# A change to a kernel

A Trainium2 kernel in raw Bass. Each change is traced through the code before it is run; then its result is given, and at the end why.

## The inputs

The reference program's inputs, by name, type and shape:

~~~text
x: float32 [8, 128, 512]
ctx_4096: float32 [8, 128, 512]
mask_1x1xSxS2_bk0: bool [1, 1, 128, 128]
mask_Bx1x4096_ff1: float32 [8, 1, 512]
g_xattn: float32 [2]
g_ffn: float32 [2]
L0_xattn_Wq: float32 [512, 4096]
L0_xattn_Wk: float32 [512, 1024]
L0_xattn_Wv: float32 [512, 1024]
L0_xattn_Wo: float32 [4096, 512]
L0_ffn_W_base: float32 [512, 512]
L0_ffn_b_base: float32 [512]
L0_ffn_lora_A: float32 [16, 8, 512]
L0_ffn_lora_B: float32 [16, 512, 8]
L0_ffn_router_W: float32 [16, 512]
L0_ffn_router_b: float32 [16]
L0_ffn_domain_prior: float32 [16]
L0_ffn_active: int32 [4]
L1_xattn_Wq: float32 [64, 128]
L1_xattn_bq: float32 [64]
L1_xattn_Wk: float32 [64, 128]
L1_xattn_bk: float32 [64]
L1_xattn_Wv: float32 [64, 128]
L1_xattn_bv: float32 [64]
L1_xattn_Wo: float32 [128, 64]
L1_xattn_bo: float32 [128]
L1_ffn_W_gate: float32 [512, 8]
L1_ffn_b_gate: float32 [8]
L1_ffn_W_e: float32 [8, 512, 512]
L1_ffn_b_e: float32 [8, 512]
~~~

## The kernel

This version passes the check below. Parts that the changes do not touch are left out, as marked.

~~~python
from contextlib import ExitStack
import concourse.bass as bass
from concourse import mybir
F32 = mybir.dt.float32
F32R = mybir.dt.float32r
U8 = mybir.dt.uint8
I32 = mybir.dt.int32
ALU = mybir.AluOpType
ACT = mybir.ActivationFunctionType
AX = mybir.AxisListType
P = 128
B = 8
D = 512
KT = D // P
N = B * P
KV = 8
G = 4
# ... lines 18 to 22 left out
ET, RANK = 16, 8
H1, DH = 8, 8
E1 = H1 * DH
VA = DH + 1
PATCH = D // P
EX = 8
CREDIT = 4
INV_SQRT_DH = float(1.0 / DH**0.5)
def flamingo_gated_two_layers(nc, x, ctx, ctx_t, mask_tq, mask_b, g_xattn, g_ffn, wq0, wk0, wv0, wo0,
# ... lines 32 to 34 left out
    with ExitStack() as stack:
        def sem(name):
            return stack.enter_context(nc.semaphore(name))
# ... lines 38 to 56 left out
        X = sb("X", [P, B, D])
        at_xt = place[0]
        xt_hi = sb("xt_hi", [P, KT, N], F32R)
        xt_lo = sb("xt_lo", [P, KT, N], F32R)
        h = sb("h", [P, 2, D])
        ident = sb("ident", [P, P])
# ... lines 63 to 73 left out
        mean = sb("mean", [P, B])
        rstd = sb("rstd", [P, B])
# ... lines 76 to 78 left out
        iota = sb("iota", [P, ET])
# ... lines 80 to 90 left out
        wq1 = sb("wq1", [P, 2, P])
        wk1 = sb("wk1", [P, 2, P])
        wv1 = sb("wv1", [P, E1])
        wo1 = sb("wo1", [E1, P])
        bq1 = sb("bq1", [P, 2])
        bk1 = sb("bk1", [P, 2])
        bv1_b = sb("bv1_b", [P, E1])
        bo1_c = sb("bo1_c", [P, 1])
        aug = sb("aug", [P, 3])
        bq1a = sb("bq1a", [P, 2])
        bk1a = sb("bk1a", [P, 2])
        wo1g = sb("wo1g", [E1, P])
        bo1g = sb("bo1g", [P, 1])
        wg = sb("wg", [P, KT, EX])
        wg_hi = sb("wg_hi", [P, KT, EX], F32R)
        wg_lo = sb("wg_lo", [P, KT, EX], F32R)
        bg = sb("bg", [P, EX])
        lower = sb("lower", [P, EX, EX])
# ... lines 109 to 126 left out
        v_ones = sb("v_ones", [P, B, 2, P + 4])
        e_w = sb("e_w", [P, 2, G * P])
        attn = sb("attn", [P, 2, G * P])
# ... lines 130 to 157 left out
        assert place[0] <= at_2
# ... lines 159 to 164 left out
        assert place[0] <= at_2
# ... lines 166 to 178 left out
        o_n = sb("o_n", [P, 2, PATCH * E1])
        o_t = sb("o_t", [E1, B, D])
        t_c = sb("t_c", [P, 2, D])
        be_b = sb("be_b", [P, 2, D])
        gl = sb("gl", [P, B, EX])
        rank_a = sb("rank_a", [P, B, EX, EX])
        rank_b = sb("rank_b", [P, B, EX, EX])
        rank = sb("rank", [P, B, EX])
        sel = sb("sel", [P, B, EX])
        place[0] = at_xt
# ... lines 189 to 195 stand in the diff
        stat_ok, aggr_ok, eps_ok, rstd_ok = sem("stat_ok"), sem("aggr_ok"), sem("eps_ok"), sem("rstd_ok")
        h_ok, ht_mm, hth_ok, htl_ok = sem("h_ok"), sem("ht_mm"), sem("hth_ok"), sem("htl_ok")
        cth_ok, ctl_ok = sem("cth_ok"), sem("ctl_ok")
        wkh_ok, wkl_ok, wvh_ok, wvl_ok = sem("wkh_ok"), sem("wkl_ok"), sem("wvh_ok"), sem("wvl_ok")
        wqh_ok, wql_ok, wo_hi_ok, wo_lo_ok = sem("wqh_ok"), sem("wql_ok"), sem("wo_hi_ok"), sem("wo_lo_ok")
        kp_mm, vp_mm, qp_mm, rot_ok, rope_ok, v_ok = sem("kp_mm"), sem("vp_mm"), sem("qp_mm"), sem("rot_ok"), sem("rope_ok"), sem("v_ok")
        s_mm, th_ok, ex_ok, e_ok = sem("s_mm"), sem("th_ok"), sem("ex_ok"), sem("e_ok")
        pv_mm, rec_ok, at_ok, at_mm = sem("pv_mm"), sem("rec_ok"), sem("at_ok"), sem("at_mm")
        ah_ok, al_ok, wo_mm, x1_ok = sem("ah_ok"), sem("al_ok"), sem("wo_mm"), sem("x1_ok")
        wb_in, ar_in, lb_in = sem("wb_in"), sem("ar_in"), sem("lb_in")
        wbh_ok, wbl_ok, bbg_ok = sem("wbh_ok"), sem("wbl_ok"), sem("bbg_ok")
        z_mm, lg_ok, lgm_ok, lge_ok = sem("z_mm"), sem("lg_ok"), sem("lgm_ok"), sem("lge_ok")
        lgs_ok, lgi_ok, al2_ok, zw_ok = sem("lgs_ok"), sem("lgi_ok"), sem("al2_ok"), sem("zw_ok")
        zt_mm, zt_ok, yb_mm, y_mm, tb_ok, x2_ok = sem("zt_mm"), sem("zt_ok"), sem("yb_mm"), sem("y_mm"), sem("tb_ok"), sem("x2_ok")
        ctxs_in = [sem("ctxs_in0"), sem("ctxs_in1")]
        maskb_in, kz_ok, va_ok = sem("maskb_in"), sem("kz_ok"), sem("va_ok")
        hc_ok, mm_ok, mf_ok = sem("hc_ok"), sem("mm_ok"), sem("mf_ok")
        pq_mm, pq_ev, cv_ok, kb_ok = sem("pq_mm"), sem("pq_ev"), sem("cv_ok"), sem("kb_ok")
        s2_mm, mx_ok, sb_ok, p_ok = sem("s2_mm"), sem("mx_ok"), sem("sb_ok"), sem("p_ok")
        wo1_ok, ot_mm, ot_ev = sem("wo1_ok"), sem("ot_mm"), sem("ot_ev")
        pt_mm, pt_ok, pv2_mm, oi_ok, on_ok = sem("pt_mm"), sem("pt_ok"), sem("pv2_mm"), sem("oi_ok"), sem("on_ok")
        gelu_ok, c2_mm, tc_ok, x3_ok = sem("gelu_ok"), sem("c2_mm"), sem("tc_ok"), sem("x3_ok")
        we_in = [sem("we_in0"), sem("we_in1")]
# ... lines 219 to 225 stand in the diff
        def heads(t):
            return t.rearrange("p (a c) -> p a c", a=4)
        def bcast(t, n):
            return t.unsqueeze(1).to_broadcast([t.shape[0], n, t.shape[-1]])
        def start_counts(engine, semaphores):
            for s in semaphores:
# ... lines 232 to 234 left out
        def _(sp):
            def load_wk(g):
                sp.dma_start(wk_raw[:, :, :], wk0.rearrange("(k p) (g n) -> g p k n", p=P, g=KV)[g]).then_inc(wk_in, 16)
            def load_wv(p):
                sp.dma_start(wv_raw[:, :, :], wv0.rearrange("(k p) (g n) -> g p k n", p=P, g=PAIRS)[p]).then_inc(wv_in, 16)
            def load_wq(g):
                sp.dma_start(wq_raw[:, :, :], wq0.rearrange("(k p) (g n) -> g p k n", p=P, g=KV)[g]).then_inc(wq_in, 16)
# ... lines 242 to 255 stand in the diff
                if g % 2 == 0:
                    sp.wait_ge(vp_mm, CREDIT + 2 * g)
                    load_wv(g // 2)
                sp.wait_ge(wo_lo_ok, CREDIT + G * g)
                load_wo(g)
                sp.wait_ge(qp_mm, CREDIT + 8 * g)
                load_wq(g)
            sp.wait_ge(qp_mm, CREDIT + 8 * KV)
            sp.dma_start(wb_raw[:, :, :], wbase_t.rearrange("(k p) n -> p k n", p=P)).then_inc(wb_in, 16)
            sp.dma_start(ar_raw[:, :, 0:P], lora_a_t.rearrange("(k p) n -> p k n", p=P)).then_inc(ar_in, 16)
            sp.dma_start(ar_raw[:, :, P:ZR], router_t.rearrange("(k p) n -> p k n", p=P)).then_inc(ar_in, 16)
            sp.dma_start(lb[:, :], lora_b).then_inc(lb_in, 16)
            sp.dma_start(bb[:, :], bbase.unsqueeze(0).to_broadcast([P, D])).then_inc(lb_in, 16)
            sp.wait_ge(x1_ok, CREDIT + B * KV)
            def load_ctx(b, j):
                sp.dma_start(ctx_s[:, j, :], ctx[b]).then_inc(ctxs_in[j], 16)
            load_ctx(0, 0)
            load_ctx(1, 1)
            for b in range(B):
                sp.dma_start(mask_bb[:, b, :], mask_b[b, 0:1, :].to_broadcast([P, D])).then_inc(maskb_in, 16)
            def load_expert(e, j):
                sp.dma_start(we_raw[:, j, :, :], we[e].rearrange("(k p) n -> p k n", p=P)).then_inc(we_in[j], 16)
                sp.dma_start(be_b[:, j, :], be[e].unsqueeze(0).to_broadcast([P, D])).then_inc(be_in[j], 16)
            sp.wait_ge(x2_ok, CREDIT + B)
            load_expert(0, 0)
            load_expert(1, 1)
            for b in range(2, B):
                sp.wait_ge(pq_mm, CREDIT + 5 * (b - 1))
                load_ctx(b, b % 2)
            for e in range(2, EX):
                sp.wait_ge(wel_ok, CREDIT + 4 * (e - 1))
                sp.wait_ge(td_ok, CREDIT + B * (e - 1))
                load_expert(e, e % 2)
            for b in range(B):
                sp.wait_ge(x4_ok, CREDIT + B * (EX - 1) + 1 + b)
                sp.dma_start(out[b], X[:, b, :]).then_inc(out_done, 16)
            sp.wait_ge(out_done, 16 * B)
        @block.gpsimd
        def _(gp):
            start_counts(gp, (ones_ok, eps_ok, rstd_ok, wkl_ok, wvl_ok, wql_ok, wo_lo_ok, rope_ok, wbl_ok, x2_ok, kz_ok,
                              va_ok, kb_ok, wel_ok))
            nc.gpsimd.memset(ln_eps[:, :], LN_EPS)
            nc.gpsimd.memset(minus_half[:, :], -0.5).then_inc(ones_ok, 1)
            nc.gpsimd.memset(ones[:, :], 1.0).then_inc(ones_ok, 1)
            nc.gpsimd.memset(v_ones[:, :, :, :], 1.0).then_inc(ones_ok, 1)
            def row_scale(n, b, j):
                gp.wait_ge(aggr_ok, CREDIT + B * n + b + 1)
                nc.gpsimd.tensor_tensor(var_eps[:, j:j + 1], mean_var[:, j, 1:2], ln_eps[:, :], ALU.add).then_inc(eps_ok, 1)
                nc.gpsimd.tensor_copy(mean[:, bass.ds(b, 1)], mean_var[:, j, 0:1])
                gp.wait_ge(eps_ok, CREDIT + B * n + b + 1)
                nc.gpsimd.tensor_tensor(rstd[:, bass.ds(b, 1)], var_eps[:, j:j + 1], minus_half[:, 0:1], ALU.pow).then_inc(rstd_ok, 1)
            def lo_part(dst, raw, hi, done):
                nc.gpsimd.tensor_tensor(dst, raw, hi.bitcast(F32), ALU.subtract).then_inc(done, 1)
            def wk_split(g):
                gp.wait_ge(wkh_ok, CREDIT + g + 1)
                lo_part(wk_lo[:, :, :], wk_raw[:, :, :], wk_hi[:, :, :], wkl_ok)
            def wv_split(p):
                gp.wait_ge(wvh_ok, CREDIT + p + 1)
                lo_part(wv_lo[:, :, :], wv_raw[:, :, :], wv_hi[:, :, :], wvl_ok)
            def wq_split(g, k):
                gp.wait_ge(wqh_ok, CREDIT + KT * g + k + 1)
                lo_part(wq_lo[:, k, :], wq_raw[:, k, :], wq_hi[:, k, :], wql_ok)
            def wo_split(g, k):
                gp.wait_ge(wo_hi_ok, CREDIT + G * g + k + 1)
                lo_part(wo_lo[:, k, :], wo_raw[:, k, :], wo_hi[:, k, :], wo_lo_ok)
            def rope_sum(g, r):
                gp.wait_ge(rot_ok, CREDIT + 10 * g + r + 1)
                if r < 2:
                    dst = k_t[:, r * HALF:(r + 1) * HALF]
                else:
                    half, head = divmod(r - 2, G)
                    dst = q_t[:, head, half * HALF:(half + 1) * HALF]
                nc.gpsimd.tensor_tensor(dst, rot_a[:, r % 2, :], rot_b[:, r % 2, :], ALU.add).then_inc(rope_ok, 1)
            def group(g, p, odd, last=False):
# ... lines 330 to 333 left out
                if last:
                    for b in range(B):
                        row_scale(1, b, b % 2)
                        if b < KT:
                            gp.wait_ge(wbh_ok, CREDIT + b + 1)
                            lo_part(wb_lo[:, b, :], wb_raw[:, b, :], wb_hi[:, b, :], wbl_ok)
                        if b == KT:
                            gp.wait_ge(wbh_ok, CREDIT + KT + 1)
                            lo_part(ar_lo[:, :, :], ar_raw[:, :, :], ar_hi[:, :, :], wbl_ok)
                    return
                wk_split(g + 1)
                for k in range(KT):
                    wq_split(g + 1, k)
                if odd:
                    wv_split(p + 1)
# ... lines 349 to 361 stand in the diff
            group(KV - 2, PAIRS - 1, False)
            group(KV - 1, PAIRS - 1, True, last=True)
            nc.gpsimd.memset(k_blk[:, :, :, :, :, :], 0.0).then_inc(kz_ok, 1)
            gp.wait_ge(x1_ok, CREDIT + B * KV)
            nc.gpsimd.memset(v_aug[:, :, :, :, :], 1.0).then_inc(va_ok, 1)
            def mixed(b, j):
                gp.wait_ge(tb_ok, CREDIT + b + 1)
                nc.gpsimd.tensor_tensor(X[:, b, :], X[:, b, :], t_b[:, j, :], ALU.add).then_inc(x2_ok, 1)
            mixed(0, 0)
            with gp.Fori(0, (B - 2) // 2) as i:
                mixed(2 * i + 1, 1)
                row_scale(2, 2 * i, 0)
                mixed(2 * i + 2, 0)
                row_scale(2, 2 * i + 1, 1)
            mixed(B - 1, 1)
            row_scale(2, B - 2, 0)
            row_scale(2, B - 1, 1)
            def keys(b, j):
                gp.wait_ge(mf_ok, CREDIT + b + 1)
                for grp in range(2):
                    gp.wait_ge(pq_ev, CREDIT + 4 * b + grp + 1)
                    for hd in range(4):
                        part = slice(32 * hd, 32 * hd + 32)
                        last = nc.gpsimd.tensor_tensor(
                            k_blk[part, j, grp, :, hd, :], heads(k_raw[part, grp, :]), heads(m_full[part, j, :]), ALU.mult)
                    last.then_inc(kb_ok, 1)
            gp.wait_ge(kz_ok, CREDIT + 1)
            gp.wait_ge(rstd_ok, CREDIT + 3 * B)
            with gp.Fori(0, B // 2) as i:
                for j in range(2):
                    keys(2 * i + j, j)
            def expert_lo(e, j, k):
                gp.wait_ge(weh_ok, CREDIT + 4 * e + k + 1)
                lo_part(we_lo[j][:, k, :], we_raw[:, j, k, :], we_hi[j][:, k, :], wel_ok)
            def attended(b, j):
                gp.wait_ge(tc_ok, CREDIT + b + 1)
                nc.gpsimd.tensor_tensor(X[:, b, :], X[:, b, :], t_c[:, j, :], ALU.add).then_inc(x3_ok, 1)
# ... lines 399 to 401 left out
            with gp.Fori(0, (B - 2) // 2) as i:
                attended(2 * i + 1, 1)
                row_scale(3, 2 * i, 0)
                attended(2 * i + 2, 0)
                row_scale(3, 2 * i + 1, 1)
            attended(B - 1, 1)
            row_scale(3, B - 2, 0)
            row_scale(3, B - 1, 1)
            with gp.Fori(0, EX // 2 - 1) as i:
# ... lines 411 to 413 left out
                    expert_lo(2 * i + 2, 0, k)
            for k in range(KT):
                expert_lo(EX - 1, 1, k)
        @block.scalar
        def _(ac):
            small = [
# ... lines 420 to 433 stand in the diff
                ac.dma_start(dst, src).then_inc(consts_in, 16)
            start_counts(ac, (ot_ev, prep_a, gates_ok, hth_ok, cth_ok, wkh_ok, wvh_ok, wqh_ok, wo_hi_ok, v_ok, th_ok, ex_ok, ah_ok, wbh_ok,
                              lge_ok, zt_ok, pq_ev, p_ok, pt_ok, gelu_ok, weh_ok, r_ok))
            def hi_part(dst, raw, done):
                nc.scalar.activation(dst, raw, ACT.Copy).then_inc(done, 1)
            def wk_split(g):
                ac.wait_ge(wk_in, 16 * g + 16)
                hi_part(wk_hi[:, :, :], wk_raw[:, :, :], wkh_ok)
            def wv_split(p):
                ac.wait_ge(wv_in, 16 * p + 16)
                hi_part(wv_hi[:, :, :], wv_raw[:, :, :], wvh_ok)
            def wq_split(g, k):
                if k == 0:
                    ac.wait_ge(wq_in, 16 * g + 16)
                hi_part(wq_hi[:, k, :], wq_raw[:, k, :], wqh_ok)
            def wo_split(g, k):
                if k == 0:
# ... lines 451 to 480 stand in the diff
                if not odd and not first:
                    for t in range(4):
                        values(p, t)
                def weights(b):
                    bank = ps[:, 2 + b % 2, :]
                    ac.wait_ge(s_mm, CREDIT + B * g + b + 1)
                    nc.scalar.activation(bank, bank, ACT.Tanh, scale=LOGIT_SCALE / CAP).then_inc(th_ok, 1)
                    ac.wait_ge(th_ok, CREDIT + B * g + b + 1)
                    nc.scalar.activation(bank, bank, ACT.Exp, scale=CAP).then_inc(ex_ok, 1)
                weights(0)
                weights(1)
                for b in range(B):
# ... lines 493 to 496 left out
                    nc.scalar.activation(at_hi[:, b % 2, :], ps[:, 6, :], ACT.Copy).then_inc(ah_ok, 1)
# ... lines 498 to 505 left out
                    elif b == 0:
                        wk_split(g + 1)
                    elif b < 1 + KT:
                        wq_split(g + 1, b - 1)
                    elif b == 1 + KT and odd:
                        wv_split(p + 1)
# ... lines 512 to 518 left out
            def row_hi(b, j):
                ac.wait_ge(ht_mm, CREDIT + B + b + 1)
                ac.wait_ge(yb_mm, CREDIT + b - 1)
                nc.scalar.activation(ht_hi[:, j, :], ps[:, j, :], ACT.Copy).then_inc(hth_ok, 1)
            def mix(b, j, more):
# ... lines 524 to 528 left out
                nc.scalar.activation(z_wt[:, j, :], ps[:, 6, 0:P], ACT.Copy).then_inc(zt_ok, 1)
            ac.wait_ge(ht_mm, CREDIT + B + 1)
            nc.scalar.activation(ht_hi[:, 0, :], ps[:, 0, :], ACT.Copy).then_inc(hth_ok, 1)
# ... lines 532 to 536 left out
            def proj_out(b, j, n):
                dst, bias = ((k_raw[:, 0, :], bk1a[:, 0:1]), (k_raw[:, 1, :], bk1a[:, 1:2]),
# ... lines 539 to 542 left out
                nc.scalar.activation(dst, ps[:, n % 2, :], ACT.Identity, bias=bias).then_inc(pq_ev, 1)
            def turned(b, u):
                ac.wait_ge(pt_mm, CREDIT + 8 * b + u + 1)
                ac.wait_ge(pv2_mm, CREDIT + 8 * b + u - 1)
                nc.scalar.activation(p_t[:, u % 2, :], ps[:, 4 + u % 2, :], ACT.Copy).then_inc(pt_ok, 1)
            def out_turned(b, j):
                ac.wait_ge(ot_mm, CREDIT + b + 1)
                nc.scalar.activation(o_t[:, b, :], ps[0:E1, 6 + j, :], ACT.Copy).then_inc(ot_ev, 1)
# ... lines 551 to 584 left out
            with ac.Fori(0, B // 2) as i:
                for j in range(2):
                    ac.wait_ge(ht_mm, CREDIT + 2 * B + 2 * i + j + 1)
                    nc.scalar.activation(xt_hi[:, :, bass.ds((2 * i + j) * P, P)], heads(ps[:, j, :]), ACT.Copy).then_inc(hth_ok, 1)
            def expert(e, j, more):
                for b in range(B):
# ... lines 591 to 596 left out
                    nc.scalar.activation(r_d[:, b % 2, :], t_d[:, b % 2, :], ACT.Relu, scale=sel[:, b, bass.ds(e, 1)]).then_inc(r_ok, 1)
            with ac.Fori(0, EX // 2 - 1) as i:
                for j in range(2):
                    expert(2 * i + j, j, True)
            expert(EX - 2, 0, True)
            expert(EX - 1, 1, False)
        @block.vector
        def _(ve):
            start_counts(ve, (wo1_ok, ctl_ok, prep_v, cap_ok, stat_ok, aggr_ok, h_ok, htl_ok, rot_ok, e_ok, rec_ok, at_ok, al_ok,
                              x1_ok, bbg_ok, lg_ok, lgm_ok, lgs_ok, lgi_ok, al2_ok, zw_ok, tb_ok, hc_ok, mm_ok, mf_ok,
                              cv_ok, mx_ok, sb_ok, oi_ok, on_ok, tc_ok, x3_ok, sel_ok, rank_ok, td_ok, x4_ok))
            def row_stats(n, b, j, ready, before=0):
                ve.wait_ge(ready, 16 if n == 0 else CREDIT + before + b + 1)
                nc.vector.bn_stats(stats[:, j, :], X[:, b, :]).then_inc(stat_ok, 1)
# ... lines 611 to 640 stand in the diff
                if r < 2:
                    ve.wait_ge(kp_mm, CREDIT + 2 * g + r + 1)
                else:
                    ve.wait_ge(qp_mm, CREDIT + 8 * g + r - 1)
                ve.wait_ge(rope_ok, CREDIT + 10 * g + r - 1)
                nc.vector.tensor_tensor(heads(rot_a[:, r % 2, :]), heads(bank), bcast(cos[:, :], 4), ALU.mult)
                nc.vector.tensor_tensor(heads(rot_b[0:64, r % 2, :]), heads(bank[64:128, :]), bcast(sin[64:128, :], 4), ALU.mult)
                nc.vector.tensor_tensor(heads(rot_b[64:128, r % 2, :]), heads(bank[0:64, :]), bcast(sin[0:64, :], 4),
                                        ALU.mult).then_inc(rot_ok, 1)
            def turned(n, b, bank):
# ... lines 651 to 666 stand in the diff
            nc.vector.tensor_scalar(absent2[:, :], absent[:, :], -BIG, None, ALU.add).then_inc(prep_v, 1)
            ve.wait_ge(prep_v, CREDIT + step + 3)
            nc.vector.tensor_tensor(route_bias[:, :], route_1[:, :], absent2[:, :], ALU.add).then_inc(prep_v, 1)
            ve.wait_ge(prep_mm, CREDIT + 1)
# ... lines 671 to 676 stand in the diff
                    ve.wait_ge(ex_ok, CREDIT + B * g + b + 1)
                    ve.wait_ge(pv_mm, CREDIT + B * g + b - 1)
                    nc.vector.tensor_tensor(heads(e_w[:, b % 2, :]), heads(ps[:, 2 + b % 2, :]), bcast(cap[:, :], G),
                                            ALU.min).then_inc(e_ok, 1)
                def scale(b):
                    o = ps[:, 4:6, 0:2 * (P + 1)].rearrange("p a (c n) -> p a c n", c=2)
                    inv = denom_inv[:, b % 2, :].rearrange("p (a c) -> p a c", a=2)
# ... lines 684 to 687 left out
                    nc.vector.tensor_tensor(attn[:, b % 2, :].rearrange("p (a c n) -> p a c n", a=2, c=2), o[:, :, :, 0:P],
                                            inv.unsqueeze(3).to_broadcast([P, 2, 2, P]), ALU.mult).then_inc(at_ok, 1)
                def lo_of(b):
                    ve.wait_ge(ah_ok, CREDIT + B * g + b + 1)
                    ve.wait_ge(wo_mm, CREDIT + B * g + b - 1)
                    nc.vector.tensor_tensor(at_lo[:, b % 2, :], ps[:, 6, :], at_hi[:, b % 2, :].bitcast(F32),
                                            ALU.subtract).then_inc(al_ok, 1)
                def add(b):
                    ve.wait_ge(wo_mm, CREDIT + B * g + b + 1)
                    nc.vector.tensor_tensor(X[:, b, :], ps[:, 7, :], X[:, b, :], ALU.add).then_inc(x1_ok, 1)
                    if last and b >= 1:
                        row_stats(1, b - 1, (b - 1) % 2, x1_ok, B * LAST)
# ... lines 700 to 727 left out
            def mix_lo(b, j):
                ve.wait_ge(hth_ok, CREDIT + B + b + 1)
                nc.vector.tensor_tensor(ht_lo[:, j, :], ps[:, j, :], ht_hi[:, j, :].bitcast(F32), ALU.subtract).then_inc(htl_ok, 1)
            def mixed(b, j):
                ve.wait_ge(y_mm, CREDIT + b + 1)
                ve.wait_ge(x2_ok, CREDIT + b - 1)
                nc.vector.scalar_tensor_tensor(t_b[:, j, :], ps[:, 4 + j, :], tanh_g[:, 2:3], bbg[:, :], ALU.mult, ALU.add).then_inc(tb_ok, 1)
            def mix(b, j, first=False, last=False):
                ve.wait_ge(z_mm, CREDIT + b + 1)
                nc.vector.tensor_tensor(lg[:, j, :], ps[:, 2 + j, P:ZR], route_bias[:, :], ALU.add).then_inc(lg_ok, 1)
                ve.wait_ge(lg_ok, CREDIT + b + 1)
                nc.vector.tensor_reduce(lg_max[:, j:j + 1], lg[:, j, :], AX.X, ALU.max, negate=True).then_inc(lgm_ok, 1)
# ... lines 740 to 742 left out
                nc.vector.tensor_tensor_reduce(out=lg_n[:, j, :], in0=lg_e[:, j, :], in1=count[:, 4, :], scale=1.0, scalar=0.0,
                                               op0=ALU.mult, op1=ALU.add, accum_out=lg_sum[:, j:j + 1]).then_inc(lgs_ok, 1)
# ... lines 745 to 749 left out
                nc.vector.tensor_tensor(z_w[:, j, :].rearrange("p (e r) -> p e r", e=ET),
                                        ps[:, 2 + j, 0:P].rearrange("p (e r) -> p e r", e=ET),
                                        alpha[:, j, :].unsqueeze(2).to_broadcast([P, ET, RANK]), ALU.mult).then_inc(zw_ok, 1)
# ... lines 753 to 756 left out
            def first_rows(b, j):
                ve.wait_ge(rstd_ok, CREDIT + B + b + 1)
# ... lines 759 to 767 left out
            def rows(b, j):
                ve.wait_ge(rstd_ok, CREDIT + B * 2 + b + 1)
                normalise(b, j, hc_ok)
                nc.vector.tensor_scalar(m_mul[:, j, :], mask_bb[:, b, :], 0.0, aug[:, 0:1], ALU.is_gt, ALU.mult).then_inc(mm_ok, 1)
            def factors(b, j):
                ve.wait_ge(mm_ok, CREDIT + b + 1)
                nc.vector.tensor_scalar(m_full[:, j, :], m_mul[:, j, :], aug[:, 1:2], None, ALU.add).then_inc(mf_ok, 1)
            def values(b, j):
                ve.wait_ge(pq_mm, CREDIT + 5 * b + 5)
                nc.vector.tensor_tensor(v_aug[:, j, :, :, 0:DH],
                                        ps[:, 0, 0:PATCH * E1].rearrange("p (a h d) -> p a h d", a=PATCH, h=H1),
                                        bv1_b[:, :].rearrange("p (h d) -> p h d", h=H1).unsqueeze(1).to_broadcast([P, PATCH, H1, DH]),
                                        ALU.add).then_inc(cv_ok, 1)
            def row_max(b, u):
                ve.wait_ge(s2_mm, CREDIT + 8 * b + u + 1)
                nc.vector.tensor_reduce(s_max[:, u % 2, :], heads(ps[:, 2 + u % 2, :]), AX.X, ALU.max).then_inc(mx_ok, 1)
            def less_max(b, u):
                ve.wait_ge(mx_ok, CREDIT + 8 * b + u + 1)
                ve.wait_ge(p_ok, CREDIT + 8 * b + u - 1)
                nc.vector.tensor_tensor(heads(s_sub[:, u % 2, :]), heads(ps[:, 2 + u % 2, :]),
                                        s_max[:, u % 2, :].unsqueeze(2).to_broadcast([P, 4, P]), ALU.subtract).then_inc(sb_ok, 1)
            def over_sums(b, j):
# ... lines 790 to 793 left out
                nc.vector.tensor_tensor(o_n[:, j, :].rearrange("p (a d) -> p a d", d=DH), o[:, :, 0:DH],
                                        o_inv[:, j, :].unsqueeze(2).to_broadcast([P, PATCH * H1, DH]), ALU.mult).then_inc(on_ok, 1)
# ... lines 796 to 815 left out
            nc.vector.tensor_scalar(wo1g[:, :], wo1[:, :], tanh_g[0:E1, 1:2], None, ALU.mult).then_inc(wo1_ok, 1)
            nc.vector.tensor_scalar(bo1g[:, :], bo1_c[:, :], tanh_g[:, 1:2], None, ALU.mult).then_inc(wo1_ok, 1)
# ... lines 818 to 824 left out
            def output(b, j):
                ve.wait_ge(c2_mm, CREDIT + b + 1)
                ve.wait_ge(x3_ok, CREDIT + b - 1)
                nc.vector.scalar_tensor_tensor(t_c[:, j, :], ps[:, 2 + j, :], bo1g[:, 0:1], mask_bb[:, b, :],
                                               ALU.add, ALU.mult).then_inc(tc_ok, 1)
            def final_rows(b, j):
                ve.wait_ge(rstd_ok, CREDIT + B * 3 + b + 1)
# ... lines 832 to 847 left out
            nc.vector.tensor_tensor(gl[:, :, :], ps[:, 3, 0:B * EX].rearrange("p (b e) -> p b e", b=B), bcast(bg[:, :], B), ALU.add).then_inc(rank_ok, 1)
# ... lines 849 to 854 left out
            nc.vector.tensor_tensor(rank_b[:, :, :, :], rank_b[:, :, :, :], lower[:, :, :].unsqueeze(1).to_broadcast([P, B, EX, EX]), ALU.mult).then_inc(rank_ok, 1)
            ve.wait_ge(rank_ok, CREDIT + 4)
            nc.vector.tensor_tensor(rank_a[:, :, :, :], rank_a[:, :, :, :], rank_b[:, :, :, :], ALU.add).then_inc(rank_ok, 1)
            ve.wait_ge(rank_ok, CREDIT + 5)
            nc.vector.tensor_reduce(rank[:, :, :], rank_a[:, :, :, :], AX.X, ALU.add).then_inc(rank_ok, 1)
            ve.wait_ge(rank_ok, CREDIT + 6)
            nc.vector.tensor_scalar(sel[:, :, :], rank[:, :, :], 1.5, 0.5, ALU.is_lt, ALU.mult).then_inc(sel_ok, 1)
            def expert(e, j):
                ve.wait_ge(be_in[j], 8 * (e - j) + 16)
                def update(b):
                    ve.wait_ge(r_ok, CREDIT + B * e + b + 1)
                    nc.vector.scalar_tensor_tensor(X[:, b, :], r_d[:, b % 2, :], tanh_g[:, 3:4], X[:, b, :],
                                                   ALU.mult, ALU.add).then_inc(x4_ok, 1)
                for b in range(B):
                    ve.wait_ge(y2_mm, CREDIT + B * e + b + 1)
                    ve.wait_ge(r_ok, CREDIT + B * e + b - 1)
                    nc.vector.tensor_tensor(t_d[:, b % 2, :], ps[:, 4 + b % 4, :], be_b[:, j, :], ALU.add).then_inc(td_ok, 1)
# ... lines 872 to 874 left out
            with ve.Fori(0, EX // 2) as i:
# ... lines 876 to 878 left out
        def _(pe):
            start_counts(pe, (ot_mm, prep_mm, ht_mm, kp_mm, vp_mm, qp_mm, yb_mm, s_mm, pv_mm, at_mm, wo_mm, z_mm, zt_mm, y_mm, pq_mm, s2_mm,
                              pt_mm, pv2_mm, c2_mm, gate_mm, y2_mm))
            def product(dst, pairs, start=True, stop=True):
                n = len(pairs)
                for k, (w_hi, w_lo, x_hi, x_lo) in enumerate(pairs):
                    nc.tensor.matmul(dst, w_hi, x_hi, start=start and k == 0, stop=False)
# ... lines 886 to 896 stand in the diff
                    pe.wait_ge(wkl_ok, CREDIT + g + 1)
# ... lines 898 to 927 stand in the diff
                    half, head = divmod(q, G)
                    cols, rows = slice(half * HALF, (half + 1) * HALF), slice(head * P, (head + 1) * P)
                    if q == 0:
                        pe.wait_ge(wql_ok, CREDIT + KT * (g + 1))
                    if first and head == 0:
# ... lines 933 to 939 stand in the diff
                    product(ps[:, q % 2, :], [(wq_hi[:, k, rows], wq_lo[:, k, rows], xt_hi[:, k, cols], xt_lo[:, k, cols])
                                              for k in range(KT)]).then_inc(qp_mm, 1)
                def next_keys(half):
                    if not last:
                        pe.wait_ge(rot_ok, CREDIT + 10 * g + 9 + half)
                        key_tile(g + 1, half)
# ... lines 946 to 951 left out
                def weighted(b):
                    pe.wait_ge(e_ok, CREDIT + B * g + b + 1)
                    pe.wait_ge(at_ok, CREDIT + B * g + b)
                    for n in range(G):
                        at = (n % 2) * (P + 1)
                        last = nc.tensor.matmul(ps[:, 4 + n // 2, at:at + P + 1], e_w[:, b % 2, n * P:(n + 1) * P],
                                                v_ones[:, b, 1 if odd else 0, 0:P + 1], start=True, stop=True)
                    last.then_inc(pv_mm, 1)
                def turn(b):
                    pe.wait_ge(at_ok, CREDIT + B * g + b + 1)
                    pe.wait_ge(al_ok, CREDIT + B * g + b)
                    for n in range(G):
                        last = nc.tensor.transpose(ps[:, 6, n * P:(n + 1) * P], attn[:, b % 2, n * P:(n + 1) * P], ident[:, :])
                    last.then_inc(at_mm, 1)
                def output(b):
                    if b == 0:
                        pe.wait_ge(wo_lo_ok, CREDIT + G * (g + 1))
                    pe.wait_ge(al_ok, CREDIT + B * g + b + 1)
                    pe.wait_ge(x1_ok, CREDIT + B * g + b)
                    product(ps[:, 7, :], [(at_hi[:, b % 2, n * P:(n + 1) * P], at_lo[:, b % 2, n * P:(n + 1) * P],
                                           wo_hi[:, n, :], wo_lo[:, n, :]) for n in range(G)]).then_inc(wo_mm, 1)
                if not odd and not first:
                    for t in range(4):
# ... lines 975 to 980 stand in the diff
                weighted(0)
                scores(2)
                query_tile(7)
                turn(0)
                for b in range(1, B):
                    weighted(b)
# ... lines 987 to 994 left out
            group(0, 0, False, first=True)
# ... lines 996 to 1003 left out
            def lora(b, j):
                pe.wait_ge(zw_ok, CREDIT + b + 1)
                pe.wait_ge(zt_ok, CREDIT + b)
                nc.tensor.transpose(ps[:, 6, 0:P], z_w[:, j, :], ident[:, :]).then_inc(zt_mm, 1)
# ... lines 1008 to 1010 left out
            def mix(b, j, first=False, last=False):
# ... lines 1012 to 1015 left out
                rows = [(ht_hi[:, j, k * P:(k + 1) * P], ht_lo[:, j, k * P:(k + 1) * P]) for k in range(KT)]
                product(ps[:, 2 + j, 0:ZR], [(*rows[k], ar_hi[:, k, :], ar_lo[:, k, :]) for k in range(KT)]).then_inc(z_mm, 1)
# ... lines 1018 to 1020 left out
                product(ps[:, 4 + j, :], [(*rows[k], wb_hi[:, k, :], wb_lo[:, k, :]) for k in range(KT)], stop=False).then_inc(yb_mm, 1)
# ... lines 1022 to 1145 left out
def _constants():
# ... lines 1147 to 1151 left out
    aug = np.zeros((P, 3), np.float32)
# ... lines 1153 to 1157 left out
    lower = np.broadcast_to(np.tril(np.ones((EX, EX), np.float32), -1), (P, EX, EX))
# ... lines 1159 to 1200 left out
~~~

## The check

Each version is built for the chip and then run in the instruction-level simulator with its race detector on. The run must end, and the outputs must be finite and agree with the reference within bounds. A version can fail by a data race, a semaphore race, a deadlock, NaN or inf, wrong values, a read of memory that it has not written, or a refusal by the build. The simulator fills memory that was never written with NaN and refuses most reads of bytes that still belong to an earlier tile.

## Change 1, to the kernel above

~~~diff
--- before.py
+++ after.py
@@ -189,7 +189,7 @@
         k_blk = sb("k_blk", [P, 2, 2, PATCH, 4, P])
         assert place[0] <= at_xt + 8 * KT * N
         ps = stack.enter_context(nc.psum_tensor("ps", [P, 8, 512], F32))
-        consts_in, x_in, ctxt_in = sem("consts_in"), [sem(f"x_in{k}") for k in range(4)], [sem(f"ctxt_in{k}") for k in range(2)]
+        consts_in, late_in, x_in, ctxt_in = sem("consts_in"), sem("late_in"), [sem(f"x_in{k}") for k in range(4)], [sem(f"ctxt_in{k}") for k in range(2)]
         wq_in, wk_in, wv_in, wo_in = sem("wq_in"), sem("wk_in"), sem("wv_in"), sem("wo_in")
         ones_ok, prep_v, prep_a, prep_mm = sem("ones_ok"), sem("prep_v"), sem("prep_a"), sem("prep_mm")
         cap_ok, gates_ok = sem("cap_ok"), sem("gates_ok")
@@ -219,7 +219,7 @@
         be_in = [sem("be_in0"), sem("be_in1")]
         weh_ok, wel_ok, gate_mm, sel_ok, rank_ok = sem("weh_ok"), sem("wel_ok"), sem("gate_mm"), sem("sel_ok"), sem("rank_ok")
         y2_mm, td_ok, r_ok, x4_ok, out_done = sem("y2_mm"), sem("td_ok"), sem("r_ok"), sem("x4_ok"), sem("out_done")
-        N_SMALL = 22
+        N_SMALL, N_LATE = 10, 12
         LAST = KV - 1
         PAIRS = KV // 2
         HALF = N // 2
@@ -242,14 +242,27 @@
             def load_wo(g):
                 sp.dma_start(wo_raw[:, :, :], wo0.rearrange("(g h p) n -> g p h n", p=P, h=G)[g]).then_inc(wo_in, 16)
             ctv = ctx_t.rearrange("(k p) n -> p k n", p=P)
+            def load_x(k):
+                sp.dma_start(X[:, 2 * k:2 * k + 2, :], x[2 * k:2 * k + 2].rearrange("b t d -> t b d")).then_inc(x_in[k], 16)
+            load_x(0)
+            load_wk(0)
             sp.dma_start(q_t[:, :, 0:HALF], ctv[:, :, 0:HALF]).then_inc(ctxt_in[0], 16)
-            load_wk(0)
+            load_wv(0)
             sp.dma_start(q_t[:, :, HALF:N], ctv[:, :, HALF:N]).then_inc(ctxt_in[1], 16)
-            load_wv(0)
-            for k in range(4):
-                sp.dma_start(X[:, 2 * k:2 * k + 2, :], x[2 * k:2 * k + 2].rearrange("b t d -> t b d")).then_inc(x_in[k], 16)
+            for k in range(1, 4):
+                load_x(k)
             load_wq(0)
             load_wo(0)
+            late = [
+                (aug[:, :], c_aug), (lower[:, :, :], c_lower),
+                (wq1[:, :, :], wq1p), (wk1[:, :, :], wk1p), (bq1[:, :], bq1p), (bk1[:, :], bk1p),
+                (wv1[:, :], wv1t), (wo1[:, :], wo1t), (bv1_b[:, :], bv1.unsqueeze(0).to_broadcast([P, E1])),
+                (bo1_c[:, :], bo1.unsqueeze(1)), (wg[:, :, :], wgate.rearrange("(k p) e -> p k e", p=P)),
+                (bg[:, :], bgate.unsqueeze(0).to_broadcast([P, EX])),
+            ]
+            assert len(late) == N_LATE
+            for dst, src in late:
+                sp.dma_start(dst, src).then_inc(late_in, 16)
             for g in range(1, KV):
                 sp.wait_ge(kp_mm, CREDIT + 2 * g)
                 load_wk(g)
@@ -349,13 +362,15 @@
                 rope_sum(g + 1, 0)
                 rope_sum(g + 1, 1)
             wk_split(0)
+            row_scale(0, 0, 0)
+            row_scale(0, 1, 1)
+            wv_split(0)
+            for b in range(2, B):
+                row_scale(0, b, b % 2)
             rope_sum(0, 0)
-            wv_split(0)
+            for k in range(KT):
+                wq_split(0, k)
             rope_sum(0, 1)
-            for b in range(B):
-                row_scale(0, b, b % 2)
-                if b >= KT:
-                    wq_split(0, b - KT)
             with gp.Fori(0, PAIRS - 1) as p:
                 group(2 * p, p, False)
                 group(2 * p + 1, p, True)
@@ -420,14 +435,10 @@
                 (ident[:, :], c_ident), (cos[:, :], c_cos), (sin[:, :], c_sin), (mask8[:, :], mask_tq),
                 (gates[:, 0:2], g_xattn.unsqueeze(0).to_broadcast([P, 2])),
                 (gates[:, 2:4], g_ffn.unsqueeze(0).to_broadcast([P, 2])),
-                (iota[:, :], c_iota), (aug[:, :], c_aug), (lower[:, :, :], c_lower),
+                (iota[:, :], c_iota),
                 (active_i[:, :], active.unsqueeze(0).to_broadcast([P, 4])),
                 (prior_b[:, :], prior.unsqueeze(0).to_broadcast([P, ET])),
                 (rb[:, :], router_b.unsqueeze(0).to_broadcast([P, ET])),
-                (wq1[:, :, :], wq1p), (wk1[:, :, :], wk1p), (bq1[:, :], bq1p), (bk1[:, :], bk1p),
-                (wv1[:, :], wv1t), (wo1[:, :], wo1t), (bv1_b[:, :], bv1.unsqueeze(0).to_broadcast([P, E1])),
-                (bo1_c[:, :], bo1.unsqueeze(1)), (wg[:, :, :], wgate.rearrange("(k p) e -> p k e", p=P)),
-                (bg[:, :], bgate.unsqueeze(0).to_broadcast([P, EX])),
             ]
             assert len(small) == N_SMALL
             for dst, src in small:
@@ -451,30 +462,39 @@
                     ac.wait_ge(wo_in, 16 * g + 16)
                     ac.wait_ge(wo_mm, CREDIT + B * g)
                 hi_part(wo_hi[:, k, :], wo_raw[:, k, :], wo_hi_ok)
-            def values(p, t):
+            def values(p, t, bank=0):
                 ac.wait_ge(vp_mm, CREDIT + 4 * p + t + 1)
-                nc.scalar.activation(v_ones[:, 2 * t:2 * t + 2, :, 0:P], ps[:, t % 2, :].rearrange("p (b s n) -> p b s n", b=2, s=2),
+                nc.scalar.activation(v_ones[:, 2 * t:2 * t + 2, :, 0:P], ps[:, bank + t % 2, :].rearrange("p (b s n) -> p b s n", b=2, s=2),
                                      ACT.Copy, scale=tanh_g[:, 0:1]).then_inc(v_ok, 1)
-            for half in range(2):
+            def ctx_split(half):
                 ac.wait_ge(ctxt_in[half], 16)
                 cols = slice(half * HALF, (half + 1) * HALF)
                 for k in range(KT):
                     hi_part(ct_hi[:, k, cols], q_t[:, k, cols], cth_ok)
-                if half == 0:
-                    wk_split(0)
+            def row_hi_first(b):
+                ac.wait_ge(ht_mm, CREDIT + b + 1)
+                nc.scalar.activation(xt_hi[:, :, b * P:(b + 1) * P], heads(ps[:, 4 + b % 2, :]), ACT.Copy).then_inc(hth_ok, 1)
+            wk_split(0)
+            ctx_split(0)
             wv_split(0)
             ac.wait_ge(prep_v, CREDIT + 1)
             nc.scalar.activation(log_prior[:, :], prior_e[:, :], ACT.Ln).then_inc(prep_a, 1)
             nc.scalar.activation(tanh_g[:, :], gates[:, :], ACT.Tanh).then_inc(gates_ok, 1)
+            ctx_split(1)
             ac.wait_ge(gates_ok, CREDIT + 1)
             ac.wait_ge(ones_ok, CREDIT + 3)
-            for t in range(4):
-                values(0, t)
-            for b in range(B):
-                ac.wait_ge(ht_mm, CREDIT + b + 1)
-                nc.scalar.activation(xt_hi[:, :, b * P:(b + 1) * P], heads(ps[:, 4 + b % 2, :]), ACT.Copy).then_inc(hth_ok, 1)
-                if b >= 3 and b < 3 + KT:
-                    wq_split(0, b - 3)
+            values(0, 0, 2)
+            values(0, 1, 2)
+            for b in range(KT):
+                row_hi_first(b)
+            for k in range(KT):
+                wq_split(0, k)
+            values(0, 2, 2)
+            row_hi_first(4)
+            row_hi_first(5)
+            values(0, 3, 2)
+            row_hi_first(6)
+            row_hi_first(7)
             def group(g, p, odd, last=False, first=False):
                 for k in range(G):
                     wo_split(g, k)
@@ -611,30 +631,36 @@
                 ve.wait_ge(stat_ok, CREDIT + B * n + b + 1)
                 ve.wait_ge(rstd_ok, CREDIT + B * n + b - 1)
                 nc.vector.bn_aggr(mean_var[:, j, :], stats[:, j, :]).then_inc(aggr_ok, 1)
-            def normalise(b, j, done):
-                nc.vector.tensor_scalar(h[:, j, :], X[:, b, :], mean[:, bass.ds(b, 1)], rstd[:, bass.ds(b, 1)],
+            def normalise(b, j, done, rows=h):
+                nc.vector.tensor_scalar(rows[:, j, :], X[:, b, :], mean[:, bass.ds(b, 1)], rstd[:, bass.ds(b, 1)],
                                         ALU.subtract, ALU.mult).then_inc(done, 1)
-            for half in range(2):
+            def ctx_lo(half):
                 cols = slice(half * HALF, (half + 1) * HALF)
                 for k in range(KT):
                     ve.wait_ge(cth_ok, CREDIT + KT * half + k + 1)
                     nc.vector.tensor_tensor(ct_lo[:, k, cols], q_t[:, k, cols], ct_hi[:, k, cols].bitcast(F32), ALU.subtract).then_inc(ctl_ok, 1)
+            def first_rows_of(b):
+                ve.wait_ge(rstd_ok, CREDIT + b + 1)
+                if b >= 4:
+                    ve.wait_ge(ht_mm, CREDIT + b - 3)
+                normalise(b, b % 2, h_ok, h if b % 4 < 2 else attn)
+            row_stats(0, 0, 0, x_in[0])
+            row_stats(0, 1, 1, x_in[0])
+            ctx_lo(0)
+            first_rows_of(0)
+            first_rows_of(1)
             ve.wait_ge(consts_in, 16 * N_SMALL)
             nc.vector.tensor_scalar(prior_e[:, :], prior_b[:, :], 1e-12, None, ALU.add).then_inc(prep_v, 1)
             nc.vector.tensor_copy(active_f[:, :], active_i[:, :]).then_inc(prep_v, 1)
             nc.vector.tensor_copy(maskf[:, :], mask8[:, :]).then_inc(prep_v, 1)
-            nc.vector.tensor_copy(wg_hi[:, :, :], wg[:, :, :]).then_inc(prep_v, 1)
             nc.vector.memset(count[:, 0, :], 0.0).then_inc(prep_v, 1)
-            nc.vector.tensor_scalar(bq1a[:, :], bq1[:, :], aug[:, 2:3], None, ALU.add).then_inc(prep_v, 1)
-            nc.vector.tensor_scalar(bk1a[:, :], bk1[:, :], aug[:, 2:3], None, ALU.add).then_inc(prep_v, 1)
-            step = 7
+            step = 4
             ve.wait_ge(prep_v, CREDIT + step)
-            nc.vector.tensor_tensor(wg_lo[:, :, :], wg[:, :, :], wg_hi[:, :, :].bitcast(F32), ALU.subtract).then_inc(prep_v, 1)
             for k in range(4):
                 nc.vector.scalar_tensor_tensor(count[:, k + 1, :], iota[:, :], active_f[:, k:k + 1], count[:, k, :],
                                                ALU.is_equal, ALU.add).then_inc(prep_v, 1)
                 ve.wait_ge(prep_v, CREDIT + step + k + 2)
-            step += 5
+            step += 4
             nc.vector.tensor_scalar(absent[:, :], count[:, 4, :], 0.5, BIG, ALU.is_gt, ALU.mult).then_inc(prep_v, 1)
             def rotate(g, r):
                 bank = ps[:, r % 2, :]
@@ -651,16 +677,29 @@
                 ve.wait_ge(hth_ok, CREDIT + B * n + b + 1)
                 nc.vector.tensor_tensor(xt_lo[:, :, b * P:(b + 1) * P], heads(ps[:, bank, :]),
                                         xt_hi[:, :, b * P:(b + 1) * P].bitcast(F32), ALU.subtract).then_inc(htl_ok, 1)
+            def turned_first(b):
+                turned(0, b, 4 + b % 2)
+            ctx_lo(1)
+            row_stats(0, 2, 0, x_in[1])
+            row_stats(0, 3, 1, x_in[1])
+            turned_first(0)
+            first_rows_of(2)
+            turned_first(1)
+            first_rows_of(3)
+            row_stats(0, 4, 0, x_in[2])
+            row_stats(0, 5, 1, x_in[2])
+            turned_first(2)
+            first_rows_of(4)
+            turned_first(3)
+            first_rows_of(5)
             rotate(0, 0)
+            row_stats(0, 6, 0, x_in[3])
+            row_stats(0, 7, 1, x_in[3])
+            first_rows_of(6)
+            first_rows_of(7)
             rotate(0, 1)
-            for b in range(B + 3):
-                if b < B:
-                    row_stats(0, b, b % 2, x_in[b // 2])
-                if 2 <= b < B + 2:
-                    ve.wait_ge(rstd_ok, CREDIT + b - 1)
-                    normalise(b - 2, b % 2, h_ok)
-                if b >= 3:
-                    turned(0, b - 3, 4 + (b - 3) % 2)
+            for b in range(4, B):
+                turned_first(b)
             ve.wait_ge(prep_a, CREDIT + 1)
             nc.vector.tensor_tensor(route_1[:, :], log_prior[:, :], rb[:, :], ALU.add).then_inc(prep_v, 1)
             ve.wait_ge(prep_v, CREDIT + step + 2)
@@ -671,6 +710,13 @@
             nc.vector.tensor_scalar(cap[:, :], ps[:, 7, 0:P], 0.5, TINY, ALU.is_lt, ALU.mult).then_inc(prep_v, 1)
             ve.wait_ge(prep_v, CREDIT + step + 5)
             nc.vector.scalar_tensor_tensor(cap[:, :], maskf[:, :], BIG, cap[:, :], ALU.mult, ALU.add).then_inc(cap_ok, 1)
+            ve.wait_ge(late_in, 16 * N_LATE)
+            nc.vector.tensor_copy(wg_hi[:, :, :], wg[:, :, :]).then_inc(prep_v, 1)
+            nc.vector.tensor_scalar(bq1a[:, :], bq1[:, :], aug[:, 2:3], None, ALU.add).then_inc(prep_v, 1)
+            nc.vector.tensor_scalar(bk1a[:, :], bk1[:, :], aug[:, 2:3], None, ALU.add).then_inc(prep_v, 1)
+            ve.wait_ge(prep_v, CREDIT + step + 8)
+            nc.vector.tensor_tensor(wg_lo[:, :, :], wg[:, :, :], wg_hi[:, :, :].bitcast(F32), ALU.subtract).then_inc(prep_v, 1)
+            ve.wait_ge(prep_v, CREDIT + step + 9)
             ve.wait_ge(cap_ok, CREDIT + 1)
             def group(g, last=False):
                 def mask(b):
@@ -886,11 +932,11 @@
                     nc.tensor.matmul(dst, w_hi, x_lo, start=False, stop=False)
                     last = nc.tensor.matmul(dst, w_lo, x_hi, start=False, stop=stop and k == n - 1)
                 return last
-            def turn_rows(n, b, j, bank):
+            def turn_rows(n, b, j, bank, rows=h):
                 pe.wait_ge(h_ok, CREDIT + B * n + b + 1)
                 pe.wait_ge(htl_ok, CREDIT + B * n + b - 1)
                 for k in range(KT):
-                    last = nc.tensor.transpose(ps[:, bank, k * P:(k + 1) * P], h[:, j, k * P:(k + 1) * P], ident[:, :])
+                    last = nc.tensor.transpose(ps[:, bank, k * P:(k + 1) * P], rows[:, j, k * P:(k + 1) * P], ident[:, :])
                 last.then_inc(ht_mm, 1)
             def key_tile(g, half):
                 if half == 0:
@@ -898,30 +944,41 @@
                 cols = slice(half * HALF, (half + 1) * HALF)
                 product(ps[:, half, :], [(wk_hi[:, k, :], wk_lo[:, k, :], ct_hi[:, k, cols], ct_lo[:, k, cols])
                                          for k in range(KT)]).then_inc(kp_mm, 1)
-            def value_tile(p, t):
+            def value_tile(p, t, bank=0):
                 if t == 0:
                     pe.wait_ge(wvl_ok, CREDIT + p + 1)
-                if t < 2:
+                if t >= 2:
+                    pe.wait_ge(v_ok, CREDIT + 4 * p + t - 1)
+                elif bank == 0:
                     pe.wait_ge(rot_ok, CREDIT + 20 * p + t + 1)
-                else:
-                    pe.wait_ge(v_ok, CREDIT + 4 * p + t - 1)
                 for c in range(2):
                     rows = slice((2 * t + c) * P, (2 * t + c + 1) * P)
-                    last = product(ps[:, t % 2, c * 2 * P:(c + 1) * 2 * P],
+                    last = product(ps[:, bank + t % 2, c * 2 * P:(c + 1) * 2 * P],
                                    [(ct_hi[:, k, rows], ct_lo[:, k, rows], wv_hi[:, k, :], wv_lo[:, k, :]) for k in range(KT)])
                 last.then_inc(vp_mm, 1)
-            for half in range(2):
-                pe.wait_ge(ctl_ok, CREDIT + KT * (half + 1))
-                key_tile(0, half)
+            def turn_first(b):
+                turn_rows(0, b, b % 2, 4 + b % 2, h if b % 4 < 2 else attn)
+            pe.wait_ge(ctl_ok, CREDIT + KT)
+            key_tile(0, 0)
+            value_tile(0, 0, 2)
+            value_tile(0, 1, 2)
+            pe.wait_ge(consts_in, 16 * N_SMALL)
+            turn_first(0)
+            turn_first(1)
             pe.wait_ge(ones_ok, CREDIT + 2)
             pe.wait_ge(prep_v, CREDIT + 3)
-            pe.wait_ge(consts_in, 16 * N_SMALL)
             nc.tensor.matmul(ps[:, 7, 0:P], ones[:, :], maskf[:, :], start=True, stop=True).then_inc(prep_mm, 1)
-            for t in range(4):
-                value_tile(0, t)
-            for b in range(B):
-                turn_rows(0, b, b % 2, 4 + b % 2)
-            pe.wait_ge(cap_ok, CREDIT + 1)
+            pe.wait_ge(ctl_ok, CREDIT + 2 * KT)
+            key_tile(0, 1)
+            turn_first(2)
+            turn_first(3)
+            value_tile(0, 2, 2)
+            turn_first(4)
+            turn_first(5)
+            value_tile(0, 3, 2)
+            turn_first(6)
+            turn_first(7)
+            pe.wait_ge(late_in, 16 * N_LATE)
             pe.wait_ge(ones_ok, CREDIT + 3)
             def group(g, p, odd, last=False, first=False):
                 def query_tile(q):
@@ -933,7 +990,7 @@
                         pe.wait_ge(htl_ok, CREDIT + 4 * half + 4)
                     if q >= 2:
                         pe.wait_ge(rot_ok, CREDIT + 10 * g + q + 1)
-                    elif odd:
+                    elif odd or first:
                         pe.wait_ge(rot_ok, CREDIT + 10 * g + q + 1)
                     else:
                         pe.wait_ge(v_ok, CREDIT + 4 * p + q + 3)
@@ -975,6 +1032,9 @@
                         value_tile(p, t)
                 for q in range(6):
                     query_tile(q)
+                if first:
+                    pe.wait_ge(v_ok, CREDIT + 4)
+                    pe.wait_ge(cap_ok, CREDIT + 1)
                 scores(0)
                 scores(1)
                 query_tile(6)
~~~

### Trace

1. Hunks in order.
 - Semaphores: `late_in` is added; `N_SMALL, N_LATE = 10, 12`.
 - SP queue: X, wk, ctx and wv loads are reordered; twelve constants move to SP on `late_in`.
 - GpSimd: `row_scale(0, b, ...)` moves ahead of `rope_sum(0, 0)`; `wv_split` and `wq_split` are re-placed.
 - Scalar: the constant list shrinks; `values` gets a bank base (banks 2, 3 at the start); `row_hi_first` on banks 4, 5; new order.
 - Vector: `normalise` may write `attn`; `ctx_lo`, `first_rows_of` and `turned_first` interleave; the `prep_v` chain loses three instructions up front plus `wg_lo`, `step` goes 7 to 4 and `step += 5` to `step += 4`; the removed work returns after `cap_ok`, behind `late_in`.
 - Tensor: `turn_rows` may read `attn`; value tiles in banks 2, 3; `cap_ok` wait moves into `group`, with a new `v_ok` wait; q=0 and q=1 wait on `rot_ok`.

2. DMA counts. The scalar list keeps ident, cos, sin, mask8, two gates, iota, active_i, prior_b and rb: ten, equal to `N_SMALL`. The late list has twelve. `late_in` is waited at 16 * 12 = 192, the full count of all its DMAs, so no partial count can pass it. This closes.

3. Row buffers. `h if b % 4 < 2 else attn`, slot `b % 2`: rows 0, 1 go to h, 2, 3 to attn, 4, 5 to h, 6, 7 to attn. Does row 4 overwrite row 0 too soon? `ve.wait_ge(ht_mm, CREDIT + b - 3)` asks for one turn at b=4, and four at b=7, whose slot held b=3. The transposes complete in program order by the Trainium skill's TensorE page, so this closes. The declaration gives `attn` 512 columns, which matches D.

4. Banks. `turn_first` uses 4 + b % 2, and `htl_ok >= CREDIT + b - 1` means row b-2 has been read by both Scalar (before `hth_ok`) and Vector. Value tile t=2 returns to bank 2 after `v_ok` 1, t=3 to bank 3 after `v_ok` 2. Query tiles 0 and 1 enter banks 0 and 1 after `rot_ok` 1 and 2. Before `scores(0)`, `pe.wait_ge(v_ok, CREDIT + 4)` covers banks 2 and 3, and `v_ones` as well. These close.

5. GpSimd order. `row_scale(0, 0, 0)` reads `ln_eps[:, :]`, written by an earlier memset on the same engine with no increment. Formerly `rope_sum(0, 0)` came first, and its `rot_ok` depended on `kp_mm`, which depended on `wkl_ok` from a GpSimd instruction after the memset. Now only `wkh_ok` and `aggr_ok` are awaited, and neither printed chain leads back to a GpSimd completion after the memset. Is it a race? The same partitions are written and read by the same core, and the GPSIMD page's warning in the Trainium skill concerns partitions that a different core wrote. Three instructions with increments and one split stand between. It stays possible, not shown.

6. Vector `prep_v` chain, counted above CREDIT (the four starting counts from `start_counts`). Old: prior_e 1, active_f 2, maskf 3, wg_hi 4, memset 5, bq1a 6, bk1a 7; `step = 7`; wg_lo 8; then k=0 gives 9, and the wait `CREDIT + step + k + 2` is 9. It matched because wg_lo held the extra unit.

7. New: prior_e 1, active_f 2, maskf 3, memset 4. `step = 4` and `ve.wait_ge(prep_v, CREDIT + step)` passes. At k=0, `scalar_tensor_tensor(count[:, 1, :] ...)` increments to 5. The next line, unchanged, is `ve.wait_ge(prep_v, CREDIT + step + k + 2)`, which is CREDIT + 6. Is there another increment that could supply the sixth? Every printed `then_inc(prep_v, 1)` is on Vector, and the remaining ones (k=1..3, `absent`, `route_1` and later) stand after this wait on the same queue. `prep_a`, `prep_mm` and `gates_ok` are different names.

8. Does the start count give slack? `start_counts(ve, (wo1_ok, ctl_ok, prep_v, ...))` is unchanged and the old chain matched exactly at 9 under it. A larger start value would have passed old waits early, before the instruction each protects; the neighbouring waits (`CREDIT + 1` for prior_e on Scalar, `CREDIT + 3` for maskf on Tensor) agree with a start of CREDIT. So no slack exists: Vector stands at 5 waiting for 6.

9. Cross-check with the later numbers. With `step += 4`, step is 8 after the loop; absent gives 9, route_1 10, and `CREDIT + step + 2` is 10, which matches. At the end absent2 gives 11 (`step + 3`), route_bias 12, cap 13 (`step + 5`), wg_hi, bq1a and bk1a 16 (`step + 8`), wg_lo 17 (`step + 9`). All of these were renumbered correctly; only the wait inside the loop still counts the departed wg_lo.

10. Consequences. Vector stops before `ctx_lo(1)`. Tensor does pass `prep_v` 3 for the mask product, then `pe.wait_ge(ctl_ok, CREDIT + 2 * KT)` needs 8 where only 4 arrived. Scalar gets through `ctx_split(1)` and the first two values, does `row_hi_first(0)` and `(1)`, then waits for `ht_mm` 3. GpSimd waits for `aggr_ok` 3 in `row_scale(0, 2, 0)`. SP waits on `kp_mm` 2. Nothing moves.

11. Before that point, is the rest orderly? Vector's `first_rows_of(0)` needs `rstd_ok` 1, and GpSimd does row_scale 0 and 1 directly after `wk_split(0)`, which needs only `wkh_ok`. Scalar does `wk_split(0)` first. Tensor's `value_tile(0, 0, 2)` needs `wvl_ok`, given after Scalar's `wv_split(0)`, which precedes the `prep_v` wait. So the chain does reach the bad wait. Had it been passed, turns 2 to 7 follow: `first_rows_of(6)` needs `ht_mm` 3, and turn 6 needs `htl_ok` 5, from `turned_first(4)` after `rotate(0, 1)`; no other cycle is found.

12. Ranking. The unanswerable wait in the `count` loop at k=0 is met on every schedule. The `ln_eps` read of step 5 comes earlier in time but is only a possible report of a race. The forecast is a hang: all engines wait behind Vector's `prep_v` at CREDIT + 6.

Verdict before the run: it deadlocks (chance of passing: 3 in 100).

### Result

The version failed with a data race.

~~~text
RaceCondition: Single-core race (core 0)
READ(ln_eps_68) without proper synchronization with prior op WRITE(ln_eps_68) which is Pool instruction #5, but this READ is only synchronized with Pool instructions through #4.
Prior Instruction I-337 :  PL Memset out=[dt.float32@ln_eps_68_set:[[1, 128], [1, 1]]] mode=Const constant=925353388 
Current Instruction I-344 :  PL TensorTensor wait:S[aggr_ok]>=5 out=[dt.float32@var_eps_64_set:[[2, 128], [1, 1]]] in=[dt.float32@mean_var_63_set+1:[[4, 128], [1, 1]], dt.float32@ln_eps_68_set:[[1, 128], [1, 1]]] op=AluOpType.add  update:S[eps_ok]++1
~~~

## Trying a fix

Step 5 located this: the TensorTensor of row_scale(0, 0, 0) waits only aggr_ok>=5, which covers Pool through #4, while the ln_eps memset is #5. Pool needs a wait on ones_ok before it. Steps 6 to 8 also hold: inside the count loop, prep_v must be awaited one lower.

~~~diff
--- before.py
+++ after.py
@@ -363,4 +363,5 @@
                 rope_sum(g + 1, 1)
             wk_split(0)
+            gp.wait_ge(ones_ok, CREDIT + 3)
             row_scale(0, 0, 0)
             row_scale(0, 1, 1)
@@ -660,5 +661,5 @@
                 nc.vector.scalar_tensor_tensor(count[:, k + 1, :], iota[:, :], active_f[:, k:k + 1], count[:, k, :],
                                                ALU.is_equal, ALU.add).then_inc(prep_v, 1)
-                ve.wait_ge(prep_v, CREDIT + step + k + 2)
+                ve.wait_ge(prep_v, CREDIT + step + k + 1)
             step += 4
             nc.vector.tensor_scalar(absent[:, :], count[:, 4, :], 0.5, BIG, ALU.is_gt, ALU.mult).then_inc(prep_v, 1)
~~~

ones_ok reaches CREDIT + 3 from memsets that Pool issued after the ln_eps memset, so the wait orders that write and cannot block; no later increment of ones_ok follows. The loop now waits for 5, 6, 7 and 8, just what its instructions supply, and step 8 fits the later waits. The printed start order shows no cycle. The remaining risk is a later race in left-out lines that the early stop hid. Chance of passing: 85 in 100.

The patched version passed the check.

The run confirms that the check accepts both hunks, run together; neither was tested alone, and nothing was run on a chip. The first cures the unordered `ln_eps` read, the second the count in the loop. `CREDIT + 3` also orders the `ones` and `v_ones` memsets before the first `row_scale`, which this read does not need: by the printed order `CREDIT + 1` already stands for the `minus_half` memset, issued after the `ln_eps` memset. That smaller count was not run. Another place is an increment on the `ln_eps` memset itself, with a wait for it.

## Why change 1 failed

The rule comes from the message: for these two GpSimd instructions the checker wants a wait or an explicit drain that covers the producer's completion, even on the same engine. In the passing kernel `rope_sum(0, 0)` gave that cover, through `rot_ok`, `kp_mm` and `wkl_ok`. The change moved `row_scale(0, 0, 0)` ahead of it, and the `aggr_ok` wait that remained covers Pool only through #4, while the `ln_eps` memset is #5.

The second fault is not the one reported. The first wait in the `count` loop asks for CREDIT + 6 on `prep_v` when only CREDIT + 5 can arrive, because every further printed increment stands behind that wait on the same queue.

On a chip: both instructions cover 128 partitions from the same start, so each core reads what it wrote itself. The GPSIMD page warns of partitions a different core wrote and does not settle same-core visibility, so harm is unclear.

The trace in hindsight. Step 5 found the exact pair, the vanished chain and the insufficient `aggr_ok` wait, then left the race "possible, not shown" because the same core writes and reads. That judged the chip, not the check, which runs a race detector. The printed code already showed what the detector asks for: `row_scale` itself waits on its own engine's `eps_ok` before reading `var_eps`, on the same partitions. Step 12 then ranked the race below the hang, although step 5's read needs no lucky schedule.

Steps 6 to 9 hold by the printed counts, and the patched version has the wait corrected to `CREDIT + step + k + 1`. That the failing version would hang there is not run; the race was reported first, so the stops in step 10 were not seen either.

To carry over. When a change moves an engine's read ahead of waits that indirectly proved an earlier write by the same engine complete, look for a remaining wait or an explicit drain that covers that write; for such a read after such a write, program order on the queue does not satisfy this race detector.
